# A change to a kernel

A Trainium2 kernel in Tile. Each change is traced through the code before it is run; then its result is given, and at the end why.

## The inputs

From the reference program:

~~~python
kernel_name = 'mk_gps_d2_gnn_r32_340c74'
~~~

The reference program's inputs, by name, type and shape:

~~~text
x: float32 [3125, 256]
src: int32 [50000]
dst: int32 [50000]
edge_attr_2: float32 [50000, 2]
edge_weight: float32 [50000]
L0_gnn_weight: float32 [256, 256]
L0_gnn_bias: float32 [256]
L0_mix_t: float32 [4]
L0_mix_w_qkv: float32 [256, 384]
L0_mix_mem_kv: float32 [2, 4, 32, 4]
L0_mix_w_out: float32 [128, 256]
L0_mix_b_out: float32 [256]
L0_mix_g_out: float32 [256]
L0_mix_g_pre: float32 [256]
L0_ffn_Wr: float32 [256, 8]
L0_ffn_W1s: float32 [256, 1024]
L0_ffn_b1s: float32 [1024]
L0_ffn_W2s: float32 [1024, 256]
L0_ffn_b2s: float32 [256]
L0_ffn_W1p: float32 [8, 256, 1024]
L0_ffn_b1p: float32 [8, 1024]
L0_ffn_W2p: float32 [8, 1024, 256]
L0_ffn_b2p: float32 [8, 256]
L1_gnn_W_forward: float32 [64, 256]
L1_gnn_W_reverse: float32 [64, 256]
L1_gnn_attn_forward: float32 [1, 4, 64]
L1_mix_Wqkv: float32 [1536, 256]
L1_mix_Wout: float32 [256, 512]
L1_mix_bout: float32 [256]
L1_ffn_W_gat: float32 [256, 16]
L1_ffn_att_src: float32 [4, 4]
L1_ffn_att_dst: float32 [4, 4]
L1_ffn_b_gat: float32 [16]
L1_ffn_ln_gamma: float32 [16]
L1_ffn_ln_beta: float32 [16]
L1_ffn_W1: float32 [4, 256, 512]
L1_ffn_b1: float32 [4, 512]
L1_ffn_W2: float32 [4, 512, 256]
L1_ffn_b2: float32 [4, 256]
L1_ffn_edge_index: int32 [2, 32768]
~~~

## The kernel

This version passes the check below. Parts that the changes do not touch are left out, as marked.

~~~python
from contextlib import ExitStack
import concourse.bass as bass
import concourse.tile as tile
from concourse import mybir
from concourse.masks import make_identity
from concourse._compat import with_exitstack
F32 = mybir.dt.float32
I32 = mybir.dt.int32
AF = mybir.ActivationFunctionType
OP = mybir.AluOpType
AX = mybir.AxisListType
PSUM = bass.MemoryType.PSUM
DRAM = bass.MemoryType.DRAM
N = 3125
D = 256
P = 125
NT = 25
CHUNKS = ((0, 4), (4, 4), (8, 4), (12, 4), (16, 3), (19, 3), (22, 3))
E = 50000
NJ = 391
LAST = E - 127 * NJ
GROUP = 8
TABLES = 4
LN_EPS = 1e-5
BIG = 1e30
def gather(nc, out, table, idx):
    nc.gpsimd.indirect_dma_start(
        out=out, out_offset=None, in_=table,
        in_offset=bass.IndirectOffsetOnAxis(ap=idx, axis=0))
def scatter(nc, table, idx, rows, add=False):
    kw = {"compute_op": OP.add} if add else {}
    nc.gpsimd.indirect_dma_start(
        out=table, out_offset=bass.IndirectOffsetOnAxis(ap=idx, axis=0),
        in_=rows, in_offset=None, **kw)
def row_bcast(ap, parts):
    return bass.AP(tensor=ap.tensor, offset=ap.offset, ap=[[0, parts], [1, ap.size()]])
def rows_of(table):
    return table.rearrange("(p t) d -> p t d", p=P)
class Kernel:
    def __init__(self, ctx, tc, a, out):
        self.tc, self.nc, self.a, self.out = tc, tc.nc, a, out
        self.const = ctx.enter_context(tc.tile_pool(name="const", bufs=1))
        self.dram = ctx.enter_context(tc.tile_pool(name="dram", bufs=1, space=DRAM))
    def constants(self):
        nc, a, c = self.nc, self.a, self.const
        self.x = c.tile([P, NT, D], F32, name="x")
        for t0, n in CHUNKS:
            nc.sync.dma_start(self.x[:, t0:t0 + n, :], rows_of(a["x"])[:, t0:t0 + n, :])
        self.ident = c.tile([128, 128], F32, name="ident")
        make_identity(nc, self.ident)
        self.below = c.tile([128, 128], F32, name="below")
        nc.gpsimd.memset(self.below, 1.0)
        nc.gpsimd.affine_select(out=self.below, in_=self.below, compare_op=OP.is_gt, fill=0.0,
                                base=0, pattern=[[-1, 128]], channel_multiplier=1)
        self.spare = c.tile([128, 1], F32, name="spare")
        nc.gpsimd.iota(self.spare, pattern=[[0, 1]], base=N, channel_multiplier=1,
                       allow_small_or_imprecise_dtypes=True)
        self.eps = c.tile([128, 1], F32, name="eps")
        nc.vector.memset(self.eps, LN_EPS)
        self.ones = c.tile([128, 1], F32, name="ones")
        nc.vector.memset(self.ones, 1.0)
        names = (("L0_ffn_b1s", 8), ("L0_ffn_b1p", 64), ("L1_ffn_b1", 16), ("L0_mix_g_pre", 2))
        total = sum(n for _, n in names)
        self.cols = c.tile([128, total], F32, name="cols")
        self.col_at = {}
        with self.tc.tile_pool(name="c_s", bufs=1) as sp, \
                self.tc.tile_pool(name="c_p", bufs=1, space=PSUM) as pp:
            st = sp.tile([total, 128], F32, name="c_st")
            r = 0
            for name, n in names:
                v = a[name]
                flat = bass.AP(tensor=v.tensor, offset=v.offset, ap=[[128, n], [1, 128]])
                nc.sync.dma_start(st[r:r + n, :], flat)
                self.col_at[name] = r
                r += n
            pt = pp.tile([128, total], F32, name="c_pt")
            nc.tensor.transpose(pt, st, self.ident[:total, :total])
            nc.vector.tensor_copy(self.cols, pt)
    def col(self, name, i):
        j = self.col_at[name] + i
        return self.cols[:, j:j + 1]
    def bcast(self, pool, name, parts=P):
        v = self.a[name]
        t = pool.tile([parts, v.size()], F32, name="b_" + name)
        self.nc.sync.dma_start(t, row_bcast(v, parts))
        return t
    def layernorm(self, pool, psum, tag, xT, xn=None):
        nc = self.nc
        st = pool.tile([P, NT, 6], F32, name="ln_st" + tag)
        mv = pool.tile([P, NT, 2], F32, name="ln_mv" + tag)
        rs = pool.tile([P, NT], F32, name="ln_rs" + tag)
        for t0, n in CHUNKS:
            s = slice(t0, t0 + n)
            for t in range(t0, t0 + n):
                nc.vector.bn_stats(st[:, t, :], self.x[:, t, :])
                nc.vector.bn_aggr(mv[:, t, :], st[:, t, :])
            nc.scalar.activation(rs[:, s], mv[:, s, 1], AF.Sqrt, bias=self.eps[:P])
            nc.vector.reciprocal(rs[:, s], rs[:, s])
            if xn is not None:
                row = xn[:, s, :]
            else:
                row = pool.tile([P, 4, D], F32, name="ln_row" + tag, bufs=2)
            for i in range(n):
                t = t0 + i
                nc.vector.tensor_scalar(row[:, i, :], self.x[:, t, :], mv[:, t, 0:1], rs[:, t:t + 1],
                                        op0=OP.subtract, op1=OP.mult)
            for k in range(2):
                pt = psum.tile([128, 4, P], F32, name="ln_pt")
                for i in range(n):
                    nc.tensor.transpose(pt[:, i, :], row[:, i, k * 128:(k + 1) * 128],
                                        self.ident[:P, :P])
                nc.scalar.copy(xT[:, k, t0 * P:(t0 + n) * P],
                               pt[:, :n, :].rearrange("p a b -> p (a b)"))
    def token_matmul(self, out, xT, t, w):
        for k in range(2):
            self.nc.tensor.matmul(out, xT[:, k, t * P:(t + 1) * P], w[:, k, :],
                                  start=(k == 0), stop=(k == 1))
    def edge_column(self, pool, ap, dtype, name, width=1):
        nc = self.nc
        t = pool.tile([128, NJ, width], dtype, name=name)
        nc.vector.memset(t, 0)
        head = bass.AP(tensor=ap.tensor, offset=ap.offset, ap=[[NJ * width, 127], [1, NJ * width]])
        tail = bass.AP(tensor=ap.tensor, offset=ap.offset + 127 * NJ * width,
                       ap=[[LAST * width, 1], [1, LAST * width]])
        nc.sync.dma_start(t[:127].rearrange("p j w -> p (j w)"), head)
        nc.sync.dma_start(t[127:128, :LAST, :].rearrange("p j w -> p (j w)"), tail)
        return t if width > 1 else t.rearrange("p j w -> p (j w)")
    def same_target(self, pool, psum, ps_name, idx_f, j0, n, weight=None, room=GROUP):
        nc = self.nc
        S = pool.tile([128, room, 128], F32, name="S", bufs=2)
        cnt = pool.tile([128, room], F32, name="cnt", bufs=2)
        for i0 in range(0, n, 4):
            m = min(4, n - i0)
            pt = psum.tile([128, 4, 128], F32, name=ps_name)
# ... lines 135 to 137 left out
            for i in range(m):
# ... lines 139 to 145 left out
                junk = pool.tile([128, 128], F32, name="junk", bufs=2)
# ... lines 147 to 150 left out
        off = pool.tile([128, room], F32, name="off", bufs=2)
        nc.vector.scalar_tensor_tensor(off[:, :n], idx_f[:, j0:j0 + n], self.spare, cnt[:, :n],
                                       op0=OP.subtract, op1=OP.mult)
        target = pool.tile([128, room], I32, name="target", bufs=3)
        nc.vector.tensor_sub(target[:, :n], idx_f[:, j0:j0 + n], off[:, :n])
        return S, target
    def layer0_mix(self):
        nc, tc, a = self.nc, self.tc, self.a
        with ExitStack() as c:
            big = c.enter_context(tc.tile_pool(name="l0", bufs=1))
            ed = c.enter_context(tc.tile_pool(name="l0e", bufs=1))
            ps_t = c.enter_context(tc.tile_pool(name="l0pt", bufs=2, space=PSUM))
            ps_m = c.enter_context(tc.tile_pool(name="l0pm", bufs=2, space=PSUM))
            ps_a = c.enter_context(tc.tile_pool(name="l0pa", bufs=2, space=PSUM))
            ps_c = c.enter_context(tc.tile_pool(name="l0pc", bufs=1, space=PSUM))
            wg = big.tile([128, 2, D], F32, name="wg")
# ... lines 167 to 170 left out
            wqkv = big.tile([128, 2, 384], F32, name="wqkv")
            nc.sync.dma_start(wqkv, a["L0_mix_w_qkv"].rearrange("(k p) m -> p k m", p=128))
            wout = big.tile([128, D], F32, name="wout")
            nc.sync.dma_start(wout, a["L0_mix_w_out"])
            mem = big.tile([128, 2, 4], F32, name="mem")
# ... lines 176 to 180 left out
            ymix = big.tile([P, NT, D], F32, name="ymix")
            nc.vector.memset(ymix, 0.0)
            zrow = big.tile([128, D], F32, name="zrow")
            nc.vector.memset(zrow, 0.0)
            tabs = []
            for k in range(TABLES):
                tab = self.dram.tile([N + 128, D], F32, name=f"acc0_{k}")
# ... lines 188 to 190 left out
            xn = big.tile([P, NT, D], F32, name="xn")
            xT = big.tile([128, 2, N], F32, name="xT0")
            self.layernorm(big, ps_a, "0", xT, xn)
            sup = self.dram.tile([N, D], F32, name="support")
            for t0, n in CHUNKS:
                st = ed.tile([P, 4, D], F32, name="sup_st", bufs=2)
                for i in range(n):
                    pm = ps_a.tile([P, D], F32, name="ln_pt")
# ... lines 199 to 201 left out
            src_f = ed.tile([128, NJ], F32, name="e_srcf")
            nc.vector.tensor_copy(src_f, src)
            def edges(j0):
                n = min(GROUP, NJ - j0)
                S, target = self.same_target(ed, ps_t, "ptgt", src_f, j0, n, wgt)
                for i in range(n):
                    j = j0 + i
                    g = ed.tile([128, D], F32, name="msg", bufs=6)
                    gather(nc, g, sup[:], dst[:, j:j + 1])
                    pm = ps_m.tile([128, D], F32, name="pmsg")
                    nc.tensor.matmul(pm, S[:, i, :], g, start=True, stop=True)
                    v = ed.tile([128, D], F32, name="summed", bufs=6)
                    nc.scalar.copy(v, pm)
                    scatter(nc, tabs[j % TABLES][:], target[:, i:i + 1], v, add=True)
# ... lines 216 to 221 left out
            qkv = big.tile([P, NT, 384], F32, name="qkv")
            for t in range(NT):
                pm = ps_a.tile([P, 384], F32, name="ln_pt")
# ... lines 225 to 227 left out
            kmx = big.tile([P, 128], F32, name="kmx")
            nc.vector.tensor_reduce(kmx, k_.rearrange("p t d -> p d t"), AX.X, OP.max)
            pt = ps_a.tile([128, P], F32, name="ln_pt")
            nc.tensor.transpose(pt, kmx, self.ident[:P, :P])
            kcol = big.tile([128, 2], F32, name="kcol")
            nc.vector.tensor_reduce(kcol[:, 0:1], pt, AX.X, OP.max)
            nc.vector.tensor_reduce(kcol[:, 1:2], mem[:, 0, :], AX.X, OP.max)
            kmax = big.tile([128, 2], F32, name="kmax")
            nc.vector.tensor_tensor(kmax[:, 0:1], kcol[:, 0:1], kcol[:, 1:2], OP.max)
            nc.vector.tensor_scalar(kmax[:, 1:2], kmax[:, 0:1], -1.0, None, op0=OP.mult)
            pt = ps_a.tile([P, 128], F32, name="ln_pt")
            nc.tensor.transpose(pt, kmax[:, 0:1].to_broadcast([128, P]), self.ident)
            kb = big.tile([P, 128], F32, name="kb")
# ... lines 241 to 243 left out
            kv_mem = big.tile([128, 2, 4], F32, name="kv_mem")
            nc.scalar.activation(kv_mem[:, 0, :], mem[:, 0, :], AF.Exp, bias=kmax[:, 1:2])
            nc.vector.tensor_copy(kv_mem[:, 1, :], mem[:, 1, :])
            memT = big.tile([4, 2, 128], F32, name="memT")
            for i in range(2):
                pt = ps_a.tile([4, 128], F32, name="ln_pt")
# ... lines 250 to 252 left out
            qs = big.tile([P, NT, 4], F32, name="qs")
# ... lines 254 to 256 left out
            qz = big.tile([P, NT, 4], F32, name="qz")
# ... lines 258 to 260 left out
            pc = ps_c.tile([128, 128], F32, name="pctx")
            pd = ps_c.tile([128, 1], F32, name="pden")
# ... lines 263 to 267 left out
            ctxT = big.tile([128, 128], F32, name="ctxT")
# ... lines 269 to 272 left out
            den = big.tile([128, 1], F32, name="den")
            nc.vector.reciprocal(den, pd)
            pm = ps_a.tile([128, D], F32, name="ln_pt")
            nc.tensor.matmul(pm, ctxT, wout, start=True, stop=True)
            cw = big.tile([128, D], F32, name="cw")
            nc.vector.tensor_scalar(cw, pm, den, 32.0 ** -0.5, op0=OP.mult, op1=OP.mult)
            for t0, n in CHUNKS:
                pt = ps_a.tile([128, 4, P], F32, name="ln_pt")
                for i in range(n):
                    nc.tensor.transpose(pt[:, i, :], q[:, t0 + i, :], self.ident[:P, :P])
                qT = ed.tile([128, 4, P], F32, name="qT", bufs=2)
                nc.scalar.copy(qT[:, :n, :], pt[:, :n, :])
                for i in range(n):
                    pm = ps_a.tile([P, D], F32, name="ln_pt")
# ... lines 287 to 295 left out
            for t0, n in CHUNKS:
                s = slice(t0, t0 + n)
                for tab in tabs:
                    r = ed.tile([P, 4, D], F32, name="sup_st", bufs=2)
                    nc.sync.dma_start(r[:, :n, :], rows_of(tab[:N])[:, s, :])
                    nc.vector.tensor_add(self.x[:, s, :], self.x[:, s, :], r[:, :n, :])
    def inverse_norm(self, pool, work, x, tag):
        nc = self.nc
        r = pool.tile([P, NT], F32, name="rn" + tag)
        for t in range(NT):
            sq = work.tile([P, D], F32, name="sq", bufs=2)
            nc.scalar.activation(sq, x[:, t, :], AF.Square, accum_out=r[:, t:t + 1])
        nc.scalar.activation(r, r, AF.Sqrt)
        nc.vector.tensor_scalar(r, r, 1e-12, None, op0=OP.max)
        nc.vector.reciprocal(r, r)
        nc.vector.tensor_scalar(r, r, float(D) ** 0.5, None, op0=OP.mult)
        return r
    def top_two(self, pool, v, ne, tag):
        nc = self.nc
        tie = pool.tile([P, ne, ne], F32, name="tie" + tag)
        nc.gpsimd.memset(tie, 1.0)
        nc.gpsimd.affine_select(out=tie, in_=tie, compare_op=OP.is_gt, fill=0.0, base=0,
                                pattern=[[1, ne], [-1, ne]], channel_multiplier=0)
        mask = pool.tile([P, NT, ne], F32, name="mask" + tag)
        rank = pool.tile([P, NT, ne], F32, name="rank" + tag)
        for t0 in range(0, NT, 5):
            s = slice(t0, t0 + 5)
            shape = [P, 5, ne, ne]
            gt = pool.tile(shape, F32, name="gt" + tag)
            eq = pool.tile(shape, F32, name="eq" + tag)
# ... lines 326 to 332 left out
        nc.vector.tensor_scalar(mask, rank, 2.0, None, op0=OP.is_lt)
        return mask
    def softmax_parts(self, pool, v, ne, tag):
        nc = self.nc
        mx = pool.tile([P, NT], F32, name="sm_mx" + tag)
        nc.vector.tensor_reduce(mx, v, AX.X, OP.max)
        ex = pool.tile([P, NT, ne], F32, name="sm_ex" + tag)
        nc.vector.tensor_sub(ex, v, mx[:, :, None].to_broadcast([P, NT, ne]))
        nc.scalar.activation(ex, ex, AF.Exp)
        return ex
    def normalise(self, pool, v, ne, tag):
        nc = self.nc
        z = pool.tile([P, NT], F32, name="nz" + tag)
        nc.vector.tensor_reduce(z, v, AX.X, OP.add)
        nc.vector.reciprocal(z, z)
        nc.vector.tensor_mul(v, v, z[:, :, None].to_broadcast([P, NT, ne]))
    def layer0_ffn(self):
        nc, tc, a = self.nc, self.tc, self.a
        NE, FC = 8, 8
        with ExitStack() as c:
            big = c.enter_context(tc.tile_pool(name="f0", bufs=1))
            wp = c.enter_context(tc.tile_pool(name="f0w", bufs=2))
            hp = c.enter_context(tc.tile_pool(name="f0h", bufs=2))
            ps_a = c.enter_context(tc.tile_pool(name="f0pa", bufs=2, space=PSUM))
            ps_h = c.enter_context(tc.tile_pool(name="f0ph", bufs=3, space=PSUM))
            ps_y = c.enter_context(tc.tile_pool(name="f0py", bufs=3, space=PSUM))
            wr = big.tile([128, 2, NE], F32, name="wr")
            nc.sync.dma_start(wr, a["L0_ffn_Wr"].rearrange("(k p) e -> p k e", p=128))
            b2 = big.tile([NE + 1, D], F32, name="b2")
            nc.sync.dma_start(b2[:NE, :], a["L0_ffn_b2p"])
            nc.sync.dma_start(b2[NE:, :], a["L0_ffn_b2s"][None, :])
            def weights(e):
                w1 = wp.tile([128, 2, FC * 128], F32, name="w1")
                w2 = wp.tile([128, FC, D], F32, name="w2")
                s1, s2 = (a["L0_ffn_W1s"], a["L0_ffn_W2s"]) if e < 0 else \
                    (a["L0_ffn_W1p"][e], a["L0_ffn_W2p"][e])
                nc.sync.dma_start(w1, s1.rearrange("(k p) f -> p k f", p=128))
                nc.sync.dma_start(w2, s2.rearrange("(c p) m -> p c m", p=128))
                return w1, w2
            xT = big.tile([128, 2, N], F32, name="xT1")
            with tc.tile_pool(name="f0l", bufs=1) as lp:
                self.layernorm(lp, ps_a, "1", xT)
            lg = big.tile([P, NT, NE], F32, name="lg")
            pl = ps_a.tile([P, NT, NE], F32, name="ln_pt")
# ... lines 377 to 382 left out
            gate = big.tile([P, NT, NE + 1], F32, name="gate")
# ... lines 384 to 387 left out
            gT = big.tile([NE + 1, N], F32, name="gT")
            for t0, n in CHUNKS:
                pt = ps_a.tile([NE + 1, 4, P], F32, name="ln_pt")
# ... lines 391 to 394 left out
            def hidden(e, w1, t0, n):
                h = hp.tile([128, FC, 4 * P], F32, name="h")
                for f in range(FC):
                    ph = ps_h.tile([128, 4 * P], F32, name="ph")
                    for k in range(2):
                        nc.tensor.matmul(ph[:, :n * P], w1[:, k, f * 128:(f + 1) * 128],
                                         xT[:, k, t0 * P:(t0 + n) * P], start=(k == 0), stop=(k == 1))
                    b = self.col("L0_ffn_b1s", f) if e < 0 else self.col("L0_ffn_b1p", e * FC + f)
                    nc.scalar.activation(h[:, f, :n * P], ph[:, :n * P], AF.Gelu, bias=b)
                return h
            def output(e, w2, t0, n, h):
                for i in range(n):
                    t = t0 + i
                    py = ps_y.tile([P, D], F32, name="py")
                    if e < 0:
                        nc.tensor.matmul(py, gT[:, t * P:(t + 1) * P], b2, start=True, stop=False)
                    for f in range(FC):
                        nc.tensor.matmul(py, h[:, f, i * P:(i + 1) * P], w2[:, f, :],
                                         start=(e >= 0 and f == 0), stop=(f == FC - 1))
                    if e < 0:
                        nc.vector.tensor_add(self.x[:, t, :], self.x[:, t, :], py)
                    else:
                        nc.vector.scalar_tensor_tensor(self.x[:, t, :], py, gate[:, t, e:e + 1],
                                                       self.x[:, t, :], op0=OP.mult, op1=OP.add)
            pending = None
            for e in range(-1, NE):
                w1, w2 = weights(e)
                for t0, n in CHUNKS:
                    h = hidden(e, w1, t0, n)
                    if pending is not None:
                        output(*pending)
                    pending = (e, w2, t0, n, h)
            output(*pending)
    def layer1_mix(self):
        nc, tc, a = self.nc, self.tc, self.a
        W, HD = 68, 64
        half = 25 * GROUP
        with ExitStack() as c:
            ed = c.enter_context(tc.tile_pool(name="l1e", bufs=1))
# ... lines 434 to 436 left out
            dst_f = ed.tile([128, NJ], F32, name="e_dstf")
            nc.vector.tensor_copy(dst_f, dst)
            ex = ed.tile([128, NJ, 4], F32, name="e_ex")
            msgs = [ed.tile([128, half, W], F32, name="msgs0"), None]
            tab1 = self.dram.tile([N, 2 * W], F32, name="tab1")
            tabs = [self.dram.tile([N + 128, 260], F32, name=f"acc1_{k}") for k in range(TABLES)]
            gp = c.enter_context(tc.tile_pool(name="l1g", bufs=2))
            def collect(j0, j1):
                m0 = 0 if j0 < half else half
                mt = msgs[0] if j0 < half else msgs[1]
                for j in range(j0, j1, GROUP):
                    n = min(GROUP, j1 - j)
                    g = gp.tile([128, GROUP, 2 * W], F32, name="g1")
# ... lines 450 to 457 left out
            with ExitStack() as m:
                big = m.enter_context(tc.tile_pool(name="l1", bufs=1))
                wk = m.enter_context(tc.tile_pool(name="l1w", bufs=2))
                ps_a = m.enter_context(tc.tile_pool(name="l1pa", bufs=2, space=PSUM))
                ps_k = m.enter_context(tc.tile_pool(name="l1pk", bufs=4, space=PSUM))
                ps_c = m.enter_context(tc.tile_pool(name="l1pc", bufs=1, space=PSUM))
                wcat = big.tile([128, 2, 2 * W], F32, name="wcat")
                attn = big.tile([4, HD], F32, name="attn")
                nc.sync.dma_start(attn, a["L1_gnn_attn_forward"][0])
                attnT = big.tile([HD, 4], F32, name="attnT")
                pt = ps_a.tile([HD, 4], F32, name="ln_pt")
                nc.tensor.transpose(pt, attn, self.ident[:4, :4])
                nc.vector.tensor_copy(attnT, pt)
                for i, name in enumerate(("L1_gnn_W_forward", "L1_gnn_W_reverse")):
                    w = wk.tile([HD, D], F32, name="w_nat")
                    nc.sync.dma_start(w, a[name])
                    for k in range(2):
                        wk_ = w[:, k * 128:(k + 1) * 128]
                        pt = ps_a.tile([128, HD], F32, name="ln_pt")
                        nc.tensor.transpose(pt, wk_, self.ident[:HD, :HD])
                        nc.vector.tensor_copy(wcat[:, k, i * W:i * W + HD], pt)
                        pt = ps_a.tile([128, 4], F32, name="ln_pt")
                        nc.tensor.matmul(pt, wk_, attnT, start=True, stop=True)
                        nc.vector.tensor_copy(wcat[:, k, i * W + HD:(i + 1) * W], pt)
                xT = big.tile([128, 2, N], F32, name="xT2")
                with tc.tile_pool(name="l1l", bufs=1) as lp:
                    self.layernorm(lp, ps_a, "2", xT)
                for t0, n in CHUNKS:
                    st = wk.tile([P, 4, 2 * W], F32, name="t1_st")
                    for i in range(n):
                        pm = ps_a.tile([P, 2 * W], F32, name="ln_pt")
# ... lines 489 to 491 left out
                zero = wk.tile([128, 260], F32, name="zero", bufs=1)
# ... lines 493 to 498 left out
            gb = c.enter_context(tc.tile_pool(name="l1b", bufs=1))
            msgs[1] = gb.tile([128, NJ - half, W], F32, name="msgs1")
            collect(half, NJ)
            ps_t = c.enter_context(tc.tile_pool(name="l1pt", bufs=2, space=PSUM))
            ps_m = c.enter_context(tc.tile_pool(name="l1pm", bufs=3, space=PSUM))
            ps_s = c.enter_context(tc.tile_pool(name="l1ps", bufs=1, space=PSUM))
# ... lines 505 to 507 left out
            real = ed.tile([128, NJ], F32, name="e_real")
# ... lines 509 to 512 left out
            mx = ed.tile([128, 4], F32, name="e_mx")
            nc.vector.tensor_reduce(mx, ex.rearrange("p j h -> p h j"), AX.X, OP.max)
            pt = ps_s.tile([4, 128], F32, name="psm")
            nc.tensor.transpose(pt, mx, self.ident)
            top = ed.tile([4, 1], F32, name="e_top")
            nc.vector.tensor_reduce(top, pt, AX.X, OP.max)
            pt = ps_s.tile([128, 4], F32, name="psm")
# ... lines 520 to 523 left out
            for j0 in range(0, NJ, GROUP):
                n = min(GROUP, NJ - j0)
                S, target = self.same_target(gb, ps_t, "ptgt", dst_f, j0, n)
                for i in range(n):
                    j = j0 + i
                    mt, jm = (msgs[0], j) if j < half else (msgs[1], j - half)
                    v = gb.tile([128, 260], F32, name="v1", bufs=4)
# ... lines 531 to 534 left out
                    pm = ps_m.tile([128, 260], F32, name="pmsg")
                    nc.tensor.matmul(pm, S[:, i, :], v, start=True, stop=True)
                    o = gb.tile([128, 260], F32, name="summed", bufs=6)
                    nc.scalar.copy(o, pm)
                    scatter(nc, tabs[j % TABLES][:], target[:, i:i + 1], o, add=True)
            for t0, n in CHUNKS:
                s = slice(t0, t0 + n)
                acc = None
                for tab in tabs:
                    r = gb.tile([P, 4, 260], F32, name="r1", bufs=4)
# ... lines 545 to 549 left out
                den = gb.tile([P, 4, 4], F32, name="den1", bufs=2)
# ... lines 551 to 555 left out
    def galerkin(self, big, wk, ps_a, ps_k, ps_c, xT):
        nc, a = self.nc, self.a
        wkv = big.tile([128, 2, 1024], F32, name="wkv")
        for c4 in range(2):
            nat = wk.tile([128, 4, D], F32, name="nat4", bufs=1)
            nc.sync.dma_start(nat, a["L1_mix_Wqkv"][512 + 512 * c4:1024 + 512 * c4, :]
                              .rearrange("(c p) d -> p c d", p=128))
            for k in range(2):
                pt = ps_a.tile([128, 4, 128], F32, name="ln_pt")
# ... lines 565 to 568 left out
        pc = ps_c.tile([128, 4, 128], F32, name="pdots")
        for t in range(NT):
            kv = wk.tile([P, 16, 64], F32, name="kv")
            for i in range(2):
                pk = ps_k.tile([P, 512], F32, name="pk")
                self.token_matmul(pk, xT, t, wkv[:, :, 512 * i:512 * i + 512])
                nc.scalar.copy(kv[:, 8 * i:8 * i + 8, :].rearrange("p a b -> p (a b)"), pk)
            mu = wk.tile([P, 16], F32, name="kv_mu")
# ... lines 577 to 579 left out
            sq = wk.tile([P, 16, 64], F32, name="kv_sq", bufs=1)
            nc.scalar.activation(sq, kv, AF.Square)
            var = wk.tile([P, 16], F32, name="kv_var")
# ... lines 583 to 585 left out
            both = wk.tile([P, 8], F32, name="kv_both")
# ... lines 587 to 594 left out
        dots = big.tile([128, 4, 128], F32, name="dots")
# ... lines 596 to 598 left out
        woT = big.tile([128, 4, D], F32, name="woT")
        nat = wk.tile([128, 2, 512], F32, name="nat4", bufs=1)
        nc.sync.dma_start(nat, a["L1_mix_Wout"].rearrange("(c p) f -> p c f", p=128))
        for cc in range(2):
            pt = ps_a.tile([128, 4, 128], F32, name="ln_pt")
# ... lines 604 to 606 left out
        m2 = big.tile([128, 4, D], F32, name="m2")
        for hp in range(4):
            pm = ps_a.tile([128, D], F32, name="ln_pt")
            nc.tensor.matmul(pm, dots[:, hp, :], woT[:, hp, :], start=True, stop=True)
            nc.vector.tensor_scalar(m2[:, hp, :], pm, 1.0 / N, None, op0=OP.mult)
        wq = wk.tile([128, 4, D], F32, name="nat4", bufs=1)
        nc.sync.dma_start(wq, a["L1_mix_Wqkv"][0:512, :].rearrange("(c p) d -> p c d", p=128))
        g = big.tile([128, 2, D], F32, name="gm")
        for k in range(2):
            pm = ps_a.tile([128, D], F32, name="ln_pt")
# ... lines 617 to 622 left out
        for t in range(NT):
            pm = ps_k.tile([P, D], F32, name="pk")
            self.token_matmul(pm, xT, t, g)
            nc.vector.tensor_add(self.x[:, t, :], self.x[:, t, :], pm)
    def layer1_ffn(self):
        nc, tc, a = self.nc, self.tc, self.a
        NE, FC = 4, 4
        NJ2 = 256
        KT, SETS = 4, 3
        R = 32
        with ExitStack() as c:
            big = c.enter_context(tc.tile_pool(name="f1", bufs=1))
            ps_a = c.enter_context(tc.tile_pool(name="f1pa", bufs=2, space=PSUM))
            ps_h = c.enter_context(tc.tile_pool(name="f1ph", bufs=2, space=PSUM))
            ps_y = c.enter_context(tc.tile_pool(name="f1py", bufs=2, space=PSUM))
            ps_e = c.enter_context(tc.tile_pool(name="f1pe", bufs=2, space=PSUM))
            es = big.tile([128, NJ2], I32, name="g_src")
            nc.sync.dma_start(es, a["L1_ffn_edge_index"][0].rearrange("(p j) -> p j", p=128))
            edi = big.tile([128, NJ2], I32, name="g_dst")
            nc.sync.dma_start(edi, a["L1_ffn_edge_index"][1].rearrange("(p j) -> p j", p=128))
            ef = big.tile([128, NJ2], F32, name="g_dstf")
            nc.vector.tensor_copy(ef, edi)
            wgat = big.tile([128, 2, 16], F32, name="wgat")
# ... lines 646 to 648 left out
            xT = big.tile([128, 2, N], F32, name="xT3")
            with tc.tile_pool(name="f1l", bufs=1) as lp:
                self.layernorm(lp, ps_a, "3", xT)
                srow = lp.tile([P, NT, 20], F32, name="srow")
                ph = ps_a.tile([P, NT, 16], F32, name="ln_pt")
# ... lines 654 to 657 left out
                prod = lp.tile([P, NT, 16], F32, name="prod")
                row = lp.tile([P, NT, R], F32, name="row0")
# ... lines 660 to 663 left out
                tabg = self.dram.tile([N, 20], F32, name="tabg")
# ... lines 665 to 669 left out
                tabs = [self.dram.tile([N + 128, R], F32, name=f"accg{k}") for k in range(KT * SETS)]
                for tab in tabs[1:]:
                    nc.sync.dma_start(rows_of(tab[:N]), row)
                row1 = lp.tile([P, NT, R], F32, name="row1")
# ... lines 674 to 677 left out
            yp = c.enter_context(tc.tile_pool(name="f1y", bufs=1))
            y = yp.tile([P, NE, NT, D], F32, name="y")
            work = c.enter_context(ExitStack())
            wk = work.enter_context(tc.tile_pool(name="f1w", bufs=2))
            ga = work.enter_context(tc.tile_pool(name="f1g", bufs=2))
            steps = NJ2 // KT
            def fetch(g):
                gs = ga.tile([128, KT, 20], F32, name="gs", bufs=4)
                gd = ga.tile([128, KT, R], F32, name="gd", bufs=4)
                for k in range(KT):
                    j = g * KT + k
                    gather(nc, gs[:, k, :], tabg[:], es[:, j:j + 1])
                for k in range(KT):
                    j = g * KT + k
                    gather(nc, gd[:, k, :], tabs[(g % SETS) * KT + k][:N], edi[:, j:j + 1])
                return gs, gd
            def fold(g, gs, gd):
                S, target = self.same_target(ga, ps_e, "ge", ef, g * KT, KT, room=KT)
                pen = ga.tile([128, KT, 128], F32, name="gpen")
                nc.scalar.activation(pen, S, AF.Copy, scale=BIG, bias=-BIG)
                e = ga.tile([128, KT, 4], F32, name="g_e")
                nc.vector.tensor_add(e, gs[:, :, 16:20], gd[:, :, 24:28])
                nc.vector.scalar_tensor_tensor(e, e, 0.2, e, op0=OP.mult, op1=OP.max)
                m = ga.tile([128, KT, 4], F32, name="g_m")
                for k in range(KT):
                    pe = ps_e.tile([128, 4, 128], F32, name="ge")
# ... lines 704 to 706 left out
                    tmp = ga.tile([128, 4, 128], F32, name="gtmp")
# ... lines 708 to 710 left out
                x8 = ga.tile([128, KT, 8], F32, name="g_x8")
# ... lines 712 to 714 left out
                v = ga.tile([128, KT, 20], F32, name="g_v")
# ... lines 716 to 720 left out
                pv = ps_a.tile([128, KT, 20], F32, name="ln_pt")
# ... lines 722 to 735 left out
            def weights(ei):
                w1 = wk.tile([128, 2, FC * 128], F32, name="fw1")
                nc.sync.dma_start(w1, a["L1_ffn_W1"][ei].rearrange("(k p) f -> p k f", p=128))
                w2 = wk.tile([128, FC, D], F32, name="fw2")
                nc.sync.dma_start(w2, a["L1_ffn_W2"][ei].rearrange("(c p) m -> p c m", p=128))
                b2 = wk.tile([P, D], F32, name="fb2")
                nc.sync.dma_start(b2, row_bcast(a["L1_ffn_b2"][ei], P))
                return w1, w2, b2
            def expert(ei, t0, n):
# ... lines 745 to 747 left out
                hs = wk.tile([128, FC, 4 * P], F32, name="fh")
                for f in range(FC):
                    ph = ps_h.tile([128, 4 * P], F32, name="fph")
# ... lines 751 to 755 left out
                for i in range(n):
                    py = ps_y.tile([P, D], F32, name="fpy")
# ... lines 758 to 771 left out
            ga = c.enter_context(tc.tile_pool(name="f1m", bufs=2))
            agg = big.tile([P, NT, 16], F32, name="agg")
            nt = KT * SETS
            for t0 in range(0, NT, 5):
                s = slice(t0, t0 + 5)
                tr = ga.tile([P, nt, 5, R], F32, name="tr", bufs=1)
                for k, tab in enumerate(tabs):
                    nc.sync.dma_start(tr[:, k, :, :], rows_of(tab[:N])[:, s, :])
                m = ga.tile([P, 5, 4], F32, name="tr_m")
                nc.vector.tensor_reduce(m, tr[:, :, :, 0:4].rearrange("p k t h -> p t h k"), AX.X, OP.max)
                cor = ga.tile([P, nt, 5, 4], F32, name="tr_c")
# ... lines 783 to 788 left out
                tot = ga.tile([P, 5, 20], F32, name="tr_t")
# ... lines 790 to 795 left out
            def all_tiles(v):
                return v[:, None, :].to_broadcast([P, NT, 16])
            nc.vector.tensor_add(agg, agg, all_tiles(vec["b_gat"]))
            mu = ga.tile([P, NT], F32, name="s_mu", bufs=1)
# ... lines 800 to 802 left out
            sq = ga.tile([P, NT, 16], F32, name="s_sq", bufs=1)
# ... lines 804 to 810 left out
            sc = ga.tile([P, NT, NE], F32, name="s_sc", bufs=1)
            nc.vector.tensor_reduce(sc, agg.rearrange("p t (h e) -> p t e h", h=4), AX.X, OP.add)
            nc.vector.tensor_scalar(sc, sc, 0.25, None, op0=OP.mult)
            with tc.tile_pool(name="f1s", bufs=1) as sp:
# ... lines 815 to 826 left out
def kernel_body(ctx: ExitStack, tc: tile.TileContext, a, out):
    k = Kernel(ctx, tc, a, out)
    k.constants()
    k.layer0_mix()
    k.layer0_ffn()
    k.layer1_mix()
    k.layer1_ffn()
_INS = [
# ... lines 835 to 842 left out
def kernel(**inputs):
# ... lines 844 to 850 left out
    for name in _INS:
        a = _np.ascontiguousarray(inputs[name])
        arrays[f"in_{name}_dram"] = a
        args[name] = nc.dram_tensor(f"in_{name}_dram", a.shape, _mybir.dt.from_np(a.dtype),
                                    kind="ExternalInput").ap()
    out = nc.dram_tensor("out_0_dram", (N, D), F32, kind="ExternalOutput").ap()
# ... lines 857 to 861 left out
~~~

## The check

Each version is built for the chip and then run in the instruction-level simulator with its race detector on. The run must end, and the outputs must be finite and agree with the reference within bounds. A version can fail by a data race, a semaphore race, a deadlock, NaN or inf, wrong values, a read of memory that it has not written, or a refusal by the build. The simulator fills memory that was never written with NaN and refuses most reads of bytes that still belong to an earlier tile. Tile gives a tile its slot at its first write; tiles of one tag take their slots in the order in which the code first writes them, while other ready work may be reordered; a deadlock over slots is found when the kernel is built.

## Change 1, to the kernel above

~~~diff
--- before.py
+++ after.py
@@ -21,6 +21,10 @@
 LAST = E - 127 * NJ
 GROUP = 8
 TABLES = 4
+BLK = 256
+NBLK = 2 * N // BLK + 8
+SLOTS = NBLK * BLK
+SW = 264
 LN_EPS = 1e-5
 BIG = 1e30
 def gather(nc, out, table, idx):
@@ -29,7 +33,7 @@
         in_offset=bass.IndirectOffsetOnAxis(ap=idx, axis=0))
 def scatter(nc, table, idx, rows, add=False):
     kw = {"compute_op": OP.add} if add else {}
-    nc.gpsimd.indirect_dma_start(
+    return nc.gpsimd.indirect_dma_start(
         out=table, out_offset=bass.IndirectOffsetOnAxis(ap=idx, axis=0),
         in_=rows, in_offset=None, **kw)
 def row_bcast(ap, parts):
@@ -346,12 +350,30 @@
         nc.vector.tensor_reduce(z, v, AX.X, OP.add)
         nc.vector.reciprocal(z, z)
         nc.vector.tensor_mul(v, v, z[:, :, None].to_broadcast([P, NT, ne]))
+    def unordered(self, group, ins):
+        self.tc.declare_no_dep(ins.ins, group=group, reason="rows of their own")
+        self.tc.add_to_no_dep_group(group, ins.ins)
+    def prepare_slots(self):
+        nc = self.nc
+        self.slots = self.dram.tile([SLOTS, SW], F32, name="slots")
+        self.y2 = self.dram.tile([2 * N + 128, D], F32, name="y2")
+        with self.tc.tile_pool(name="ps", bufs=1) as sp:
+            e = sp.tile([128, SW], F32, name="empty")
+            nc.vector.memset(e, 0.0)
+            nc.vector.memset(e[:, 258:260], -1.0)
+            nc.vector.tensor_copy(e[:, 260:261], self.spare)
+            nc.sync.dma_start(self.slots[:].rearrange("(b p) w -> p b w", p=128),
+                              e[:, None, :].to_broadcast([128, SLOTS // 128, SW]))
+            self.b1p = self.dram.tile([8, 128, 8], F32, name="b1p")
+            c0 = self.col_at["L0_ffn_b1p"]
+            nc.sync.dma_start(self.b1p[:].rearrange("e p f -> p e f"),
+                              self.cols[:, c0:c0 + 64].rearrange("p (e f) -> p e f", e=8))
     def layer0_ffn(self):
         nc, tc, a = self.nc, self.tc, self.a
         NE, FC = 8, 8
         with ExitStack() as c:
             big = c.enter_context(tc.tile_pool(name="f0", bufs=1))
-            wp = c.enter_context(tc.tile_pool(name="f0w", bufs=2))
+            wp = c.enter_context(tc.tile_pool(name="f0w", bufs=3))
             hp = c.enter_context(tc.tile_pool(name="f0h", bufs=2))
             ps_a = c.enter_context(tc.tile_pool(name="f0pa", bufs=2, space=PSUM))
             ps_h = c.enter_context(tc.tile_pool(name="f0ph", bufs=3, space=PSUM))
@@ -361,17 +383,20 @@
             b2 = big.tile([NE + 1, D], F32, name="b2")
             nc.sync.dma_start(b2[:NE, :], a["L0_ffn_b2p"])
             nc.sync.dma_start(b2[NE:, :], a["L0_ffn_b2s"][None, :])
-            def weights(e):
-                w1 = wp.tile([128, 2, FC * 128], F32, name="w1")
-                w2 = wp.tile([128, FC, D], F32, name="w2")
-                s1, s2 = (a["L0_ffn_W1s"], a["L0_ffn_W2s"]) if e < 0 else \
-                    (a["L0_ffn_W1p"][e], a["L0_ffn_W2p"][e])
-                nc.sync.dma_start(w1, s1.rearrange("(k p) f -> p k f", p=128))
-                nc.sync.dma_start(w2, s2.rearrange("(c p) m -> p c m", p=128))
-                return w1, w2
+            w1s = wp.tile([128, 2, FC * 128], F32, name="w1")
+            w2s = wp.tile([128, FC, D], F32, name="w2")
+            nc.sync.dma_start(w1s, a["L0_ffn_W1s"].rearrange("(k p) f -> p k f", p=128))
+            nc.sync.dma_start(w2s, a["L0_ffn_W2s"].rearrange("(c p) m -> p c m", p=128))
             xT = big.tile([128, 2, N], F32, name="xT1")
-            with tc.tile_pool(name="f0l", bufs=1) as lp:
-                self.layernorm(lp, ps_a, "1", xT)
+            rows = big.tile([P, NT, SW], F32, name="rows")
+            nc.vector.memset(rows[:, :, 261:SW], 0.0)
+            self.layernorm(big, ps_a, "1", xT, rows[:, :, 0:D])
+            above = big.tile([128, 128], F32, name="above")
+            nc.gpsimd.memset(above, 1.0)
+            nc.gpsimd.affine_select(out=above, in_=above, compare_op=OP.is_gt, fill=0.0, base=0,
+                                    pattern=[[1, 128]], channel_multiplier=-1)
+            full = big.tile([128, 128], F32, name="full")
+            nc.vector.memset(full, 1.0)
             lg = big.tile([P, NT, NE], F32, name="lg")
             pl = ps_a.tile([P, NT, NE], F32, name="ln_pt")
             for t in range(NT):
@@ -385,6 +410,63 @@
             g8 = gate[:, :, :NE]
             nc.vector.tensor_mul(g8, rw, mask)
             self.normalise(big, g8, NE, "g")
+            pre = ps_h.tile([P, NT, NE], F32, name="ph")
+            tot = ps_h.tile([P, NT, NE], F32, name="ph")
+            flat = mask.rearrange("p t e -> p (t e)")
+            nc.tensor.matmul(pre.rearrange("p t e -> p (t e)"), above[:P, :P], flat,
+                             start=True, stop=True)
+            nc.tensor.matmul(tot.rearrange("p t e -> p (t e)"), full[:P, :P], flat,
+                             start=True, stop=True)
+            cnt = big.tile([P, NE, NT], F32, name="cnt")
+            nc.vector.tensor_copy(cnt, tot.rearrange("p t e -> p e t"))
+            run = big.tile([P, NE, NT], F32, name="run")
+            zero = big.tile([P, NT], F32, name="zero")
+            nc.vector.memset(zero, 0.0)
+            for e in range(NE):
+                nc.vector.tensor_tensor_scan(run[:, e, :], cnt[:, e, :], zero, 0.0, OP.add, OP.add)
+            nbi = big.tile([P, NE], I32, name="nbi")
+            nb = big.tile([P, NE], F32, name="nb")
+            nc.vector.tensor_scalar(nb, run[:, :, NT - 1], float(BLK - 1), None, op0=OP.add)
+            nc.vector.tensor_copy(nbi, nb)
+            nc.vector.tensor_scalar(nbi, nbi, BLK.bit_length() - 1, None, op0=OP.logical_shift_right)
+            nc.vector.tensor_copy(nb, nbi)
+            end = big.tile([P, NE], F32, name="end")
+            nc.vector.tensor_tensor_scan(end, nb, zero[:, :NE], 0.0, OP.add, OP.add)
+            first = big.tile([P, NE], F32, name="first")
+            nc.vector.tensor_sub(first, end, nb)
+            which = big.tile([1, NBLK, NE], F32, name="which")
+            nc.gpsimd.iota(which, pattern=[[1, NBLK], [0, NE]], base=0, channel_multiplier=0,
+                           allow_small_or_imprecise_dtypes=True)
+            nc.vector.tensor_tensor(which, which, first[:1, None, :].to_broadcast([1, NBLK, NE]), OP.is_ge)
+            exf = big.tile([1, NBLK], F32, name="exf")
+            nc.vector.tensor_reduce(exf, which[:, :, 1:], AX.X, OP.add)
+            exi = big.tile([1, NBLK], I32, name="exi")
+            nc.vector.tensor_copy(exi, exf)
+            nc.vector.tensor_sub(run, run, cnt)
+            nc.vector.scalar_tensor_tensor(run, first[:, :, None].to_broadcast([P, NE, NT]), float(BLK), run,
+                                           op0=OP.mult, op1=OP.add)
+            val = big.tile([P, NT, NE], F32, name="val")
+            nc.vector.scalar_tensor_tensor(val, pre, 1.0, run.rearrange("p e t -> p t e"),
+                                           op0=OP.add, op1=OP.add)
+            nc.vector.tensor_mul(val, val, mask)
+            ab = big.tile([P, 2, NT], F32, name="ab")
+            nc.vector.tensor_reduce(ab[:, 0, :], val, AX.X, OP.max)
+            nc.vector.tensor_reduce(ab[:, 1, :], val, AX.X, OP.add)
+            nc.vector.tensor_sub(ab[:, 1, :], ab[:, 1, :], ab[:, 0, :])
+            for i in range(2):
+                sel = big.tile([P, NT, NE], F32, name="sel", bufs=2)
+                nc.vector.tensor_tensor(sel, val, ab[:, i, :, None].to_broadcast([P, NT, NE]), OP.is_equal)
+                nc.vector.tensor_mul(sel, sel, g8)
+                nc.vector.tensor_reduce(rows[:, :, D + i], sel, AX.X, OP.add)
+            nc.vector.tensor_scalar(ab, ab, 1.0, None, op0=OP.subtract)
+            nc.vector.tensor_copy(rows[:, :, D + 2:D + 4].rearrange("p t i -> p i t"), ab)
+            nc.gpsimd.iota(rows[:, :, D + 4:D + 5], pattern=[[1, NT], [0, 1]], base=0, channel_multiplier=NT,
+                           allow_small_or_imprecise_dtypes=True)
+            abi = big.tile([P, 2, NT], I32, name="abi")
+            nc.vector.tensor_copy(abi, ab)
+            for t in range(NT):
+                for i in range(2):
+                    self.unordered("slots", scatter(nc, self.slots[:], abi[:, i, t:t + 1], rows[:, t, :]))
             gT = big.tile([NE + 1, N], F32, name="gT")
             for t0, n in CHUNKS:
                 pt = ps_a.tile([NE + 1, 4, P], F32, name="ln_pt")
@@ -392,39 +474,96 @@
                     nc.tensor.transpose(pt[:, i, :], gate[:, t0 + i, :], self.ident[:P, :P])
                 nc.vector.tensor_copy(gT[:, t0 * P:(t0 + n) * P],
                                       pt[:, :n, :].rearrange("p a b -> p (a b)"))
-            def hidden(e, w1, t0, n):
+            def hidden(t0, n):
                 h = hp.tile([128, FC, 4 * P], F32, name="h")
                 for f in range(FC):
                     ph = ps_h.tile([128, 4 * P], F32, name="ph")
                     for k in range(2):
-                        nc.tensor.matmul(ph[:, :n * P], w1[:, k, f * 128:(f + 1) * 128],
+                        nc.tensor.matmul(ph[:, :n * P], w1s[:, k, f * 128:(f + 1) * 128],
                                          xT[:, k, t0 * P:(t0 + n) * P], start=(k == 0), stop=(k == 1))
-                    b = self.col("L0_ffn_b1s", f) if e < 0 else self.col("L0_ffn_b1p", e * FC + f)
-                    nc.scalar.activation(h[:, f, :n * P], ph[:, :n * P], AF.Gelu, bias=b)
-                return h
-            def output(e, w2, t0, n, h):
+                    nc.scalar.activation(h[:, f, :n * P], ph[:, :n * P], AF.Gelu,
+                                         bias=self.col("L0_ffn_b1s", f))
+                return t0, n, h
+            def output(t0, n, h):
                 for i in range(n):
                     t = t0 + i
                     py = ps_y.tile([P, D], F32, name="py")
-                    if e < 0:
-                        nc.tensor.matmul(py, gT[:, t * P:(t + 1) * P], b2, start=True, stop=False)
                     for f in range(FC):
-                        nc.tensor.matmul(py, h[:, f, i * P:(i + 1) * P], w2[:, f, :],
-                                         start=(e >= 0 and f == 0), stop=(f == FC - 1))
-                    if e < 0:
-                        nc.vector.tensor_add(self.x[:, t, :], self.x[:, t, :], py)
-                    else:
-                        nc.vector.scalar_tensor_tensor(self.x[:, t, :], py, gate[:, t, e:e + 1],
-                                                       self.x[:, t, :], op0=OP.mult, op1=OP.add)
+                        nc.tensor.matmul(py, h[:, f, i * P:(i + 1) * P], w2s[:, f, :],
+                                         start=(f == 0), stop=False)
+                    nc.tensor.matmul(py, gT[:, t * P:(t + 1) * P], b2, start=False, stop=True)
+                    nc.vector.tensor_add(self.x[:, t, :], self.x[:, t, :], py)
             pending = None
-            for e in range(-1, NE):
-                w1, w2 = weights(e)
-                for t0, n in CHUNKS:
-                    h = hidden(e, w1, t0, n)
-                    if pending is not None:
-                        output(*pending)
-                    pending = (e, w2, t0, n, h)
-            output(*pending)
+            for t0, n in CHUNKS:
+                nxt = hidden(t0, n)
+                if pending is not None:
+                    output(*pending)
+                pending = nxt
+            base = big.tile([128, BLK // 128], F32, name="slot_no")
+            nc.gpsimd.iota(base, pattern=[[128, BLK // 128]], base=0, channel_multiplier=1,
+                           allow_small_or_imprecise_dtypes=True)
+            SB = BLK // 128
+            def block_in(b):
+                e = nc.sync.value_load(exi[0:1, b:b + 1], min_val=0, max_val=NE - 1)
+                w1 = wp.tile([128, 2, FC * 128], F32, name="w1")
+                w2 = wp.tile([128, FC, D], F32, name="w2")
+                b1 = wp.tile([128, FC], F32, name="b1")
+                rw_ = wp.tile([128, SB, SW], F32, name="srow")
+                nc.sync.dma_start(rw_, self.slots[b * BLK:(b + 1) * BLK, :].rearrange("(i p) w -> p i w", p=128))
+                nc.sync.dma_start(w1, a["L0_ffn_W1p"][bass.ds(e, 1)].rearrange("o (k p) f -> p (o k) f", p=128))
+                nc.sync.dma_start(w2, a["L0_ffn_W2p"][bass.ds(e, 1)].rearrange("o (c p) m -> p (o c) m", p=128))
+                nc.sync.dma_start(b1, self.b1p[bass.ds(e, 1)].rearrange("o p f -> p (o f)"))
+                return w1, w2, b1, rw_
+            def block_hidden(b, w1, w2, b1, r):
+                xs = hp.tile([128, 2, BLK], F32, name="xs")
+                pt = ps_a.tile([128, 2, SB, 128], F32, name="ln_pt")
+                for k in range(2):
+                    for i in range(SB):
+                        nc.tensor.transpose(pt[:, k, i, :], r[:, i, k * 128:(k + 1) * 128], self.ident)
+                nc.vector.tensor_copy(xs, pt.rearrange("p k i b -> p k (i b)"))
+                h = hp.tile([128, FC, BLK], F32, name="h")
+                for f in range(FC):
+                    ph = ps_h.tile([128, BLK], F32, name="ph")
+                    for k in range(2):
+                        nc.tensor.matmul(ph, w1[:, k, f * 128:(f + 1) * 128], xs[:, k, :],
+                                         start=(k == 0), stop=(k == 1))
+                    nc.scalar.activation(h[:, f, :], ph, AF.Gelu, bias=b1[:, f:f + 1])
+                own = hp.tile([128, SB, 4], F32, name="own")
+                nc.vector.scalar_tensor_tensor(own[:, :, 0], base, float(b * BLK), r[:, :, D + 2],
+                                               op0=OP.add, op1=OP.is_equal)
+                nc.vector.tensor_sub(own[:, :, 1], r[:, :, D], r[:, :, D + 1])
+                nc.vector.tensor_mul(own[:, :, 1], own[:, :, 1], own[:, :, 0])
+                nc.vector.tensor_add(own[:, :, 1], own[:, :, 1], r[:, :, D + 1])
+                nc.vector.scalar_tensor_tensor(own[:, :, 2], own[:, :, 0], -float(N), r[:, :, D + 4],
+                                               op0=OP.mult, op1=OP.add)
+                to = hp.tile([128, SB], I32, name="to")
+                nc.vector.tensor_scalar(to, own[:, :, 2], float(N), None, op0=OP.add)
+                return w2, h, own, to
+            def block_out(w2, h, own, to):
+                for i in range(SB):
+                    py = ps_y.tile([128, D], F32, name="py")
+                    for f in range(FC):
+                        nc.tensor.matmul(py, h[:, f, i * 128:(i + 1) * 128], w2[:, f, :],
+                                         start=(f == 0), stop=(f == FC - 1))
+                    yo = hp.tile([128, D], F32, name="yo", bufs=4)
+                    nc.vector.tensor_scalar(yo, py, own[:, i, 1:2], None, op0=OP.mult)
+                    self.unordered("y2", scatter(nc, self.y2[:], to[:, i:i + 1], yo))
+            todo = None
+            for b in range(NBLK):
+                ins = block_in(b)
+                nxt = block_hidden(b, *ins)
+                if b == 0:
+                    output(*pending)
+                else:
+                    block_out(*todo)
+                todo = nxt
+            block_out(*todo)
+            for t0, n in CHUNKS:
+                s = slice(t0, t0 + n)
+                for i in range(2):
+                    r = hp.tile([P, 4, D], F32, name="yr", bufs=2)
+                    nc.sync.dma_start(r[:, :n, :], rows_of(self.y2[i * N:(i + 1) * N])[:, s, :])
+                    nc.vector.tensor_add(self.x[:, s, :], self.x[:, s, :], r[:, :n, :])
     def layer1_mix(self):
         nc, tc, a = self.nc, self.tc, self.a
         W, HD = 68, 64
@@ -827,6 +966,7 @@
 def kernel_body(ctx: ExitStack, tc: tile.TileContext, a, out):
     k = Kernel(ctx, tc, a, out)
     k.constants()
+    k.prepare_slots()
     k.layer0_mix()
     k.layer0_ffn()
     k.layer1_mix()
~~~

### Trace

**Step 1. Hunks in order.**
1. Constants: BLK=256, NBLK=6250//256+8=32, SLOTS=8192, SW=264.
2. `scatter` returns its instruction.
3. `unordered` drops dependencies inside a group. `prepare_slots` adds DRAM `slots` [8192,264], `y2` [6378,256], `b1p` [8,128,8], and SBUF `empty`.
4. `f0w` goes from 2 to 3 bufs.
5. Shared weights load under tags w1 and w2. New tiles are `rows` [125,25,264], `above`, `full`; the layernorm scratch moves into `big`.
6. Routing: `pre` and `tot` (tag ph), counts, block-to-expert map `exi`, slot numbers `ab`/`abi`, 50 scatters into `slots`.
7. `hidden`/`output` serve the shared expert only. The block loop adds tags b1, srow, xs, own, to, yo and reuses h, ln_pt, ph, py. It scatters into `y2` and reads back through `yr`.
8. `prepare_slots()` is called after `constants()`.

**Step 2. SBUF per partition in layer0_ffn.**
- const: x 25600, ident and below 1024, cols 360, small tiles: about 27.1 KB.
- big: xT 25000, rows 26400, gT 12500, b2 1024, above and full 1024, `which` 1024, tags of about 800 B (lg, gate, mask, rank, softmax, cnt, run, val, two sel) about 8 KB, gt and eq 2560, layernorm about 1 KB, small about 1 KB: about 80 KB.
- f0w: (8192+8192+32+2112)×3 = 55.6 KB.
- f0h: h 16000×2, xs 2048×2, yo 1024×4, yr 4096×2: 48.5 KB.

The total is about 211,000 B. The Trainium skill, "SBUF — State Buffer", gives about 208 KiB (212,992 B) usable, so bytes are needed.

**Step 3. The same sum in bytes, padded to 32.**
- const: 25600+512+512+96+384 = 27104.
- f0w: 3×(8192+8192+32+2112) = 55584.
- f0h: 32000+4096+4096+8192+64+64 = 48512.
- big, printed: wr 64, b2 1024, xT 25024, rows 26400, ln 608+224+128, above and full 1024, lg 800, tie 256, mask 800, rank 800, gt and eq 2560, sm_mx 128, sm_ex 800, gate 928, nz 128, cnt/run/val 2400, zero 128, nbi/nb/end/first 128, which 1024, exf/exi 256, ab/abi 448, sel 1600, gT 12512, slot_no 32 = 80224.

The sum is 211,424 B, which is about 1,400 B under about 212,800. Lines 377 to 387 and part of `top_two` are left out, so further small tiles cannot be counted. The printed tiles fit with a thin margin.

**Step 4. PSUM.** The pools hold 2+3+3 = 8 banks and no tag is new. The `pt` [128,2,2,128] is 2048 B, exactly one bank. `pre` and `tot` are 800 B each and take two of three ph slots. Both are released by VectorE ops that precede `hidden` and need nothing from it. In `output`, the start flag sits on f==0 and the gT·b2 matmul accumulates last in the same tile, which forms one clean group.

**Step 5. Ranks.** `above` has value j−p>0, so as lhsT it sums rows p<j: `pre` is the exclusive count within tile t. `run−cnt` is the exclusive count over tiles. Hence val = first·256 + rank + 1, masked. The mask holds two entries per token and they lie in different experts' ranges, so max and sum−max separate them, with both ≥1. `is_equal` therefore never matches a masked zero. The slots are unique, and the 50 unordered scatters touch disjoint rows.

**Step 6. Does the block count fit?** nb=(count+255)>>8. The counts add to 6250, so Σnb ≤ (6250+8·255)/256 = 32.38, at most 32 = NBLK. The top slot is at most 8191. `exf` counts experts e≥1 with first[e]≤b. With nb=(3,0,4,…), first=(0,3,3,7,…), b=3 gives 2, which skips the empty expert correctly. Unused tail blocks get 7, inside `max_val`. The shift runs on I32 in place with an immediate 8. The raw-bit immediate handling belongs to the builder, and the printed lines show no fault there.

**Step 7. Is every byte of `rows` written?** The layernorm writes 0:256, the reduces write 256 and 257, the `ab` copy writes 258:260, iota writes 260, and the memset writes 261:264. The iota value p·25+t matches `rows_of`, which uses "(p t)". All 264 columns have a writer before the scatter.

**Step 8. `slots` and `b1p`.** The fill DMA covers all 8192 rows, with row b·128+p taking partition p of `empty`. Column 260 is N+p, since the partition of a row in `rw_` "(i p)" is also row mod 128. The source has partitions outermost and a step-0 middle dimension, and the Trainium skill, "DMA: Bandwidth & Descriptors", allows a source to repeat. Each engine gets 512 runs of 1056 B. In `b1p`, [e,p,f] = cols[p, 8+8e+f] matches the old `col(…, e*FC+f)`. The fill and the `rw_` reads are outside group "slots", so the calls as printed leave fill→scatter and scatter→read tracked.

**Step 9. Targets in `y2`.** own0=1 when the slot number equals column 258. Then the gate is r[D] and to = tok−N+N = tok. Otherwise the gate is r[D+1] and to = tok+N. Every token writes rows tok and tok+3125 once, so rows 0..6249 are all written before `yr` reads them. An empty slot has −1 in column 258, gate 0, and to = 2N+p in 6250..6377, which is in bounds. Its input is zero, so the values are finite.

**Step 10. Do empty slots collide?** Within one DMA the 128 targets differ. Across DMAs they do not: 8192−6250 = 1942 empty slots map onto 128 spare rows, about 15 writes per row. Any two scatters with an empty slot on the same partition write row 6250+p, and `self.unordered("y2", …)` removes their order. In the tail blocks, i=0 and i=1 are back to back. The Trainium skill, "DMA: Bandwidth & Descriptors", states that two DMAs on one queue are not ordered. The four `yo` slots give a wait only from a scatter four back. The scatter for i=1 waits on its own `yo` and `to`, and nothing links it to the completion of i=0. The bytes are zeros and are never read, so values are unharmed. The write-after-write overlap is real, and the stated reason "rows of their own" is false for these rows. It arises on every input: 64 half-blocks share the padding, and padding sits at the end of each expert's range, so partition 127 is empty in the last half-block of every partly filled expert and in whole empty half-blocks. Since 6250 tokens need about 28 or 29 blocks, adjacent all-empty halves occur at b=29..31. Whether the detector honours the declaration is not stated; the Trainium skill does not say.

**Step 11. Slot cycles.** Tag w2: w2s takes slot 0 and blocks 0 and 1 take slots 1 and 2. Block 2 needs w2s released by `output(*pending)`, issued at b==0. Later, block b needs block b−3, whose `block_out` ran at b−2. Tag h (2 slots): chunk 6 is pending, chunk 5 is already output, so block 0 gets a slot. Block 1 needs chunk 6, freed at b==0. `own` and `to` of block b need block b−2, output at b−1. No cycle forms. The 32 `value_load` registers on the sync engine are a build risk that cannot be counted.

**Step 12. Weighing.** The arithmetic, coverage and slot order hold. A build refusal is possible from the margin of about 1.4 KB or from registers, but no printed line forces one. The riskiest access is the unordered `y2` scatter, where spare rows are shared between DMAs in flight. The `declare_no_dep` call is the only line that could close it, and it removes the order instead of supplying one. The overlap occurs on every schedule, so the forecast is a data race on `y2` rows 6250..6377.

Verdict before the run: it fails with a data race (chance of passing: 40 in 100).

### Result

The version failed with a data race.

~~~text
RaceCondition: Single-core race (core 0)
WRITE(y2_100) without proper synchronization with prior op WRITE(y2_100) that updates DMASW6_49 to 1680, but this WRITE only waited on DMASW6_49 >= 1664. Both are SDMA packets (numbered per (queue, engine) ring, over the whole run, in the order their producers registered them): prior is packet #838 on SWDGE queue 0 (qPoolDynamic) engine 0; current is packet #839 on SWDGE queue 0 (qPoolDynamic) engine 0: same ring (engine 0), but no packet from #838 up to (not including) #839 carries DMB or WB, and a bit on the later packet itself orders nothing before it. Remedy: DMB or WB on the earlier packe [cut]
Prior Instruction I-8811 :  PL DMACopy wait:S[DVE_49]>=1364 out=[dt.float32@y2_100_set:[[256, 6378], [1, 256]]] in=[dt.float32@yo_8807_set:[[256, 128], [1, 256]], dt.int32@to_8703_set:[[2, 128], [1, 1]], R[Pool_last_index_8809]] queue=qPoolDynamic mode=Copy oob_is_err=True cce_op=AluOpType.bypass single_packet=False ant_dge_precooked=False  update:S[DMASW6_49]+=16
Current Instruction I-8825 :  PL DMACopy wait:S[DVE_49]>=1365 out=[dt.float32@y2_100_set:[[256, 6378], [1, 256]]] in=[dt.float32@yo_8821_set:[[256, 128], [1, 256]], dt.int32@to_8703_set+1:[[2, 128], [1, 1]], R[Pool_last_index_8823]] queue=qPoolDynamic mode=Copy oob_is_err=True cce_op=AluOpType.bypass single_packet=False ant_dge_precooked=False  update:S[DMASW7_49]+=16
~~~

## Trying a fix

Step 10 found this: I-8811 and I-8825 are the `y2` scatters for i=0 and i=1 (`to_8703`, `to_8703+1`), packets #838 and #839 on engine 0, unordered through shared spare rows. The message's remedy is cut. Each empty slot needs its own row, which keeps the group's declaration true.

~~~diff
--- before.py
+++ after.py
@@ -357,12 +357,12 @@
         nc = self.nc
         self.slots = self.dram.tile([SLOTS, SW], F32, name="slots")
-        self.y2 = self.dram.tile([2 * N + 128, D], F32, name="y2")
+        self.y2 = self.dram.tile([2 * N + SLOTS, D], F32, name="y2")
         with self.tc.tile_pool(name="ps", bufs=1) as sp:
-            e = sp.tile([128, SW], F32, name="empty")
+            e = sp.tile([128, SLOTS // 128, SW], F32, name="empty")
             nc.vector.memset(e, 0.0)
-            nc.vector.memset(e[:, 258:260], -1.0)
-            nc.vector.tensor_copy(e[:, 260:261], self.spare)
-            nc.sync.dma_start(self.slots[:].rearrange("(b p) w -> p b w", p=128),
-                              e[:, None, :].to_broadcast([128, SLOTS // 128, SW]))
+            nc.vector.memset(e[:, :, 258:260], -1.0)
+            nc.gpsimd.iota(e[:, :, 260:261], pattern=[[128, SLOTS // 128], [0, 1]], base=N,
+                           channel_multiplier=1, allow_small_or_imprecise_dtypes=True)
+            nc.sync.dma_start(self.slots[:].rearrange("(b p) w -> p b w", p=128), e)
             self.b1p = self.dram.tile([8, 128, 8], F32, name="b1p")
             c0 = self.col_at["L0_ffn_b1p"]
~~~

Column 260 of an empty slot s becomes N+s, so its target is 2N+s, in 6250..14441 and inside the enlarged `y2`. All 8192 targets are then distinct, and the scatters may stay unordered. `empty` grows to 67584 B per partition, beside about 27 KB of constants, and its pool closes before `layer0_mix`. The fill remains one DMA. What remains is a fault that the race hid, in the values or in later code; it weighs little. Chance of passing: 85 in 100.

The patched version passed the check.

The run confirms that `y2` with a row per empty slot passes, with the space and the later code; it was not run on a chip. The patch cures the fault for the check: `unordered` stays and its reason becomes true, with no order added. It gives up memory: `y2` grows from 6378 to 14442 rows and `empty` is larger. The "slots" group already writes distinct rows and needs no mending.

## Why change 1 failed

Sharing a ring does not order two DMAs' writes; the message and the Trainium skill, "DMA: Bandwidth & Descriptors", agree on this. Before the change the table `y2` did not exist. The `same_target` scatters also reuse `spare` rows, but carry no `declare_no_dep`, so Tile orders them. By the code a chip's result is unharmed (not run): the colliding rows receive zeros, and `yr` reads only rows below 6250.

On a chip. Only the checker objects to this; by the code and the pages no harm to the result on a chip follows (not run).

The trace in hindsight. Step 10 decided it, by the right cause. Its words "6250 tokens" are false: 3125 tokens fill 6250 slots. "about 28 or 29 blocks" and "b=29..31" were a guess: Σnb lies between 25 and 32, and even routing (about 781 per expert) gives 32 with no empty tail. The collision survives that, since some expert then pads at least 243 slots, emptying partitions in both halves of a block.

Step 3's sum recounts to 211,424 B but assumed that the left-out calls allocate in `big`. Step 8's tracking claim rested on unprinted `declare_no_dep` behaviour.

The results settle the doubts: the detector checks despite the declaration, and the build accepted the space and the 32 `value_load` calls. The patched version passed with the group kept, which bears out that the shared rows were the fault. The trace named no second fault.

To carry over. When a change declares indirect scatters into one table free of dependencies, compute the target row of every lane, padding lanes included, and check that no row repeats within one DMA, or across DMAs that no other wait orders. Dump rows indexed by partition alone repeat in every scatter that has an empty lane there.
